# A change to a kernel

A Trainium2 kernel in raw Bass. Each change is traced through the code before it is run; then its result is given, and at the end why.

## The inputs

From the reference program:

~~~python
kernel_name = 'mk_pixart_seq_d1_seqx_r2_87c654'
~~~

The reference program's inputs, by name, type and shape:

~~~text
x: float32 [16, 224, 512]
cond_1024: float32 [16, 512]
ctx_1024: float32 [16, 750, 512]
L0_xcond_W_mod: float32 [512, 3072]
L0_xcond_b_mod: float32 [3072]
L0_xcond_W_qkv: float32 [512, 1536]
L0_xcond_b_qkv: float32 [1536]
L0_xcond_W_proj: float32 [512, 512]
L0_xcond_b_proj: float32 [512]
L0_xcond_W_qc: float32 [512, 512]
L0_xcond_b_qc: float32 [512]
L0_xcond_W_kvc: float32 [512, 1024]
L0_xcond_b_kvc: float32 [1024]
L0_xcond_W_cproj: float32 [512, 512]
L0_xcond_b_cproj: float32 [512]
L0_xcond_W_mlp1: float32 [512, 2048]
L0_xcond_b_mlp1: float32 [2048]
L0_xcond_W_mlp2: float32 [2048, 512]
L0_xcond_b_mlp2: float32 [512]
~~~

## The kernel

This version passes the check below. Parts that the changes do not touch are left out, as marked.

~~~python
from contextlib import ExitStack
import concourse.bass as bass
from concourse import mybir
ALU = mybir.AluOpType
ACT = mybir.ActivationFunctionType
F32 = mybir.dt.float32
F32R = mybir.dt.float32r
AX_X = mybir.AxisListType.X
P = 128
B, N, H = 16, 224, 512
S = 750
NH, HD = 16, 32
# ... lines 13 to 48 left out
def alloc(nc, ctx, phase):
    def sb(name, shape, dt=F32):
        return ctx.enter_context(nc.sbuf_tensor(f"{phase}_{name}", shape, dt))
    def ps(name, shape=(P, 512)):
        return ctx.enter_context(nc.psum_tensor(f"{phase}_{name}", list(shape), F32))
    sems = []
    def sem(name):
        sems.append(nc.alloc_semaphore(f"{phase}_{name}"))
        return sems[-1]
# ... lines 58 to 61 left out
    return sb, ps, sem
# ... lines 63 to 95 left out
        last = pool.memset(kst[j][TERMS * HD:TERMS * HD + 2].bitcast(F32), 1.0)
# ... lines 97 to 100 left out
def self_phase(nc, x, cond_t, w_mod, b_mod, w_qkv, b_qkv_t, w_proj, b_proj, w_qc, b_qc_t, gates, x1, qc, mod_t,
               context, w_kvc, b_kvc_t, wqkv, wqkv_raw, wkv, wkv_raw, c_in, seam, ident, neg_half, eps):
    with ExitStack() as ctx:
        sb, ps, sem = alloc(nc, ctx, "self")
# ... lines 105 to 127 left out
        psum = sb("psum", [QN, HPG + 1, N])
# ... lines 129 to 133 left out
        natq = [sb(f"natq_{s}", [P, KC, N], F32R) for s in "hl"]
# ... lines 135 to 141 left out
        seam.x_at, seam.kst_at, seam.qst_at, seam.qst_end = x_at, kst_at, qst_at, qst_end
        seam.free_at, seam.natq = prT_at, natq
        seam.room = Room(nc, "cross", prT_at, kst_at)
        seam.low = Room(nc, "cross", seam.spare_at, x_at)
        seam.kst = [room.take(f"kst{g}", [ROWS, HPG, S], F32R) for g, room in enumerate((seam.room, seam.low))]
        seam.qst = [seam.room.take(f"qst{g}", [ROWS, HPG, N], F32R) for g in range(2)]
        seam.nat_at = (qst_at - 4 * KC * S, qst_end - 4 * KC * S)
        seam.cT = [nc.alloc_sbuf_tensor_at(f"cross_cT_{s}", [P, KC, S], F32R, offset=at) for s, at in zip("hl", (x_at, kst_at))]
        seam.nat = [nc.alloc_sbuf_tensor_at(f"cross_nat_{s}", [P, KC, S], F32R, offset=at) for s, at in zip("hl", seam.nat_at)]
        seam.vt = nc.alloc_sbuf_tensor_at("cross_vt0", [SN, ST, H], F32, offset=qst_at)
        vt = sb("vt", [QN, 2, QT, H])
        ones = sb("ones", [QN, HD])
        ou = sb("ou", [P, N])
        nmax = sb("nmax", [QN, 2, HPG, QT])
# ... lines 156 to 161 stand in the diff
        ve1, ve2 = sb("ve1", [QN, QT]), sb("ve2", [QN, QT])
        rs1, rs2 = sb("rs1", [QN, QT]), sb("rs2", [QN, QT])
        nm1, nm2 = sb("nm1", [QN, QT]), sb("nm2", [QN, QT])
        st_c, mv_c = sb("st_c", [SN, ST, 6]), sb("mv_c", [SN, ST, 2])
# ... lines 166 to 172 stand in the diff
        x_loaded, res_loaded, gate_loaded = sem("x_loaded"), sem("res_loaded"), sem("gate_loaded")
        stats1, mvs1, vareps1, rstd1, nmr1, xhat1 = (sem(s) for s in ("stats1", "mvs1", "vareps1", "rstd1", "nmr1", "xhat1"))
        stats2, mvs2, vareps2, rstd2, nmr2, xhat2 = (sem(s) for s in ("stats2", "mvs2", "vareps2", "rstd2", "nmr2", "xhat2"))
        xT_ps, xT_v, xT_h, xT_l = sem("xT_ps"), sem("xT_v"), sem("xT_h"), sem("xT_l")
        k_ps, k_h, k_l = sem("k_ps"), sem("k_h"), sem("k_l")
        q_ps, q_h, q_l = sem("q_ps"), sem("q_h"), sem("q_l")
        c_ps, c_h, c_l = sem("c_ps"), sem("c_h"), sem("c_l")
        v_ps, v_done = sem("v_ps"), sem("v_done")
        k_stacked = [sem(f"k_stacked{p}") for p in range(2)]
        q_stacked = [sem(f"q_stacked{p}") for p in range(2)]
        first_q = [sem(f"first_q{j}") for j in range(HPG)]
        scored, maxed, m_h, m_ps, m_row, m_in = (sem(s) for s in ("scored", "maxed", "m_h", "m_ps", "m_row", "m_in"))
        turned, exped, p_summed, constant = (sem(s) for s in ("turned", "exped", "p_summed", "constant"))
# ... lines 186 to 205 left out
        MOD_BANK = (sc_ps[0], sc_ps[1], or_ps, pj_ps[1], pj_ps[0], pj_ps[1])
# ... lines 207 to 266 left out
        def tile_bank(o, t):
            return (st_ps + sc_ps)[t % 4] if o else pj_ps[t % 2]
# ... lines 269 to 272 left out
        def v_bank(t):
            return pj_ps[t % 2] if t in (2, 3) else sc_ps[t % 2]
# ... lines 275 to 289 left out
        def late(b, h, att, prv):
            if h >= LAG:
                return [(b, h - LAG)] if att else []
            return [(b.plus(-1), h - LAG + NH)] if prv else []
# ... lines 294 to 303 left out
        def _(sp):
# ... lines 305 to 331 left out
            def store_qc(b):
                sp.wait_ge(c_l, b.n(2, 2))
                for s in range(2):
                    sp.dma_start(qc[b.c, s].rearrange("(g p) n -> p g n", p=P), natq[s][:].bitcast(F32)).then_inc(qc_out, 16)
# ... lines 336 to 355 left out
            def body(b, att, nxt, prv, old):
# ... lines 357 to 382 left out
                if nxt:
                    stack(a, q_l, natq, qst, q_stacked, (0, 0, 1), early)
                if att:
                    place_maxima(b, 2)
                if nxt and b.c == 0:
                    stack(a, q_l, natq, qst, q_stacked, (0, 0, 1), range(2, HPG))
# ... lines 389 to 421 left out
            stack(Batch(0), q_l, natq, qst, q_stacked, (0, 0, 1))
# ... lines 423 to 425 left out
        def _(pe):
# ... lines 427 to 436 left out
            def channels(kind, o, c, m, w, first_chunk, src, done, halves=None):
                at = (first_chunk + m) * P
                for k in range(KC):
# ... lines 440 to 442 left out
                    last = product(pe, pj_ps[c][:, m * N:(m + 1) * N], (w[0][:, k, at:at + P], w[1][:, k, at:at + P]),
# ... lines 444 to 446 left out
            def tokens(kind, o, t, part, w, at, src, done):
                for k in range(2 * part, 2 * part + 2):
                    weights_ready(kind, t, part, o, k)
                    last = product(pe, pj_ps[t][0:QN, :], tuple(s[:, k, t * QN:(t + 1) * QN] for s in src),
# ... lines 451 to 588 left out
            def body(b, att, nxt, prv, old):
                for h in range(NH):
                    for o, l in late(b, h, att, prv):
# ... lines 592 to 622 left out
                    if b.c == 1 and h == 15:
                        pe.wait_ge(mlp_rows, 2)
                        turn_rows(pj_ps[1], lambda n, k: wm_mlp[0:B, n, 0, k * P:(k + 1) * P], mod_turned)
# ... lines 626 to 635 left out
            keep_warm(pe, pj_ps[0], ident, 16)
# ... lines 637 to 659 left out
        def _(dve):
# ... lines 661 to 673 left out
            def modulate(b, c):
# ... lines 675 to 678 left out
                for k in range(2):
                    m = 2 * c + k
                    last = dve.tensor_scalar(xv[:, m], bank[:, k * N:(k + 1) * N], mod_t[:, KC + m, b.c:b.c + 1],
                                             mod_t[:, m, b.c:b.c + 1], ALU.mult, ALU.add)
                last.then_inc(xT_v, 1)
            def lows(b, c, high, low, bias, first_chunk, dst):
                dve.wait_ge(high, b.n(2, c + 1))
                for m in range(2):
                    last = dve.scalar_tensor_tensor(out=dst[1][:, 2 * c + m], in0=pj_ps[c][:, m * N:(m + 1) * N],
                                                    scalar=bias[:, first_chunk + m:first_chunk + m + 1],
                                                    in1=dst[0][:, 2 * c + m].bitcast(F32), op0=ALU.add, op1=ALU.subtract)
                last.then_inc(low, 1)
            def add_bias(b, t):
# ... lines 692 to 695 left out
                dve.tensor_tensor(y[:, t], pj_ps[t][0:QN, :], bproj[:], ALU.add).then_inc(proj_done, 1)
            def low_o(b, g):
                dve.wait_ge(oT_h, b.n(KC, g + 1))
                dve.scalar_tensor_tensor(out=oT[1][:, g], in0=ou[:], scalar=bqkv[:, 2 * KC + g:2 * KC + g + 1],
                                         in1=oT[0][:, g].bitcast(F32), op0=ALU.add, op1=ALU.subtract).then_inc(oT_l, 1)
            def low_y(b, c):
                dve.wait_ge(yT_h, b.n(2, c + 1))
                dve.tensor_tensor(yT[1][:, 2 * c:2 * c + 2], tx_ps[:, 0:2 * N].rearrange("p (m n) -> p m n", m=2),
                                  yT[0][:, 2 * c:2 * c + 2].bitcast(F32), ALU.subtract).then_inc(yT_l, 1)
            def low_wkv(i):
                k, at = wkv_part(i)
                dve.wait_ge(wkv_h, i + 1)
                dve.tensor_tensor(wkv[1][:, k, at], wkv_raw[:, k, at], wkv[0][:, k, at].bitcast(F32), ALU.subtract).then_inc(wkv_l, 1)
# ... lines 709 to 720 left out
            def low_context(o, t):
# ... lines 722 to 725 left out
                dve.tensor_tensor(seam.cT[1][:, :, at], tile_bank(o, t)[:, 0:KC * SN].rearrange("p (k n) -> p k n", k=KC),
                                  seam.cT[0][:, :, at].bitcast(F32), ALU.subtract).then_inc(seam.cT_l, 1)
            def low_k(i):
                g, (c0, cn) = i // 2, KHALVES[i % 2]
                dve.wait_ge(seam.k_h, i + 1)
                dve.scalar_tensor_tensor(out=seam.nat[1][:, g, c0:c0 + cn], in0=k_bank(i)[:, 0:cn], scalar=seam.bkv[:, g:g + 1],
                                         in1=seam.nat[0][:, g, c0:c0 + cn].bitcast(F32), op0=ALU.add, op1=ALU.subtract).then_inc(seam.k_l, 1)
# ... lines 733 to 739 left out
            def split_maxima(b, g):
# ... lines 741 to 745 left out
                dve.tensor_tensor(mrow[1][:], turned, mrow[0][:].bitcast(F32), ALU.subtract).then_inc(m_row, 1)
# ... lines 747 to 753 left out
            def evict(kind, c, part, o):
                if kind == "k" and part == 1:
                    lows(o, c, k_h, k_l, bqkv, KC + 2 * c, nat)
                if kind == "q" and part == 1:
                    lows(o, c, q_h, q_l, bqs, 2 * c, natq)
                if kind == "c" and part == 1:
                    lows(o, c, c_h, c_l, bqcs, 2 * c, natq)
                if kind == "p" and part == 1:
                    add_bias(o, c)
            def body(b, att, nxt, prv, old):
                z, y2, far_b = b.plus(-1), b.plus(-2), b.plus(2)
                for h in range(NH):
                    if h % HPG == HPG - 1 and att:
                        split_maxima(b, h // HPG)
                    for f in fills(b, h, "kqcpv")[0:1]:
                        evict(*f)
# ... lines 770 to 773 left out
                    for f in fills(b, h, "kqcpv")[1:]:
                        evict(*f)
# ... lines 776 to 819 left out
            def low_w(i):
                raw, high, low, factor = CHUNKS[i]
                dve.wait_ge(w_h, i + 1)
                dve.scalar_tensor_tensor(out=low, in0=raw, scalar=factor, in1=high.bitcast(F32), op0=ALU.mult,
                                         op1=ALU.subtract).then_inc(w_l, 1)
            def first_rows(i, one):
                dve.wait_ge(mod_ps, i + 1)
                dve.scalar_tensor_tensor(out=vt[0:B, 0, i], in0=MOD_BANK[i][0:B, :], scalar=one, in1=bm[:, MOD[i] * H:(MOD[i] + 1) * H],
                                         op0=ALU.add, op1=ALU.add).then_inc(mod_rows, 1)
            def gate_rows(i):
                dve.wait_ge(mod_ps, i + 1)
                dve.wait_ge(bm_gates_in, 32)
                dve.tensor_tensor(wm_gates[0:B, i - 2, 0], MOD_BANK[i][0:B, :], bm_gates[i - 2][:], ALU.add).then_inc(rows_done, 1)
# ... lines 833 to 841 left out
            def keep_bias():
                dve.wait_ge(bm_turned, 1)
                dve.tensor_copy(bm_t[:, 0:KC], columns(st_ps[1])[:, 0:KC])
                dve.tensor_scalar(bm_t[:, KC:2 * KC], columns(st_ps[1])[:, KC:2 * KC], 1.0, None, ALU.add).then_inc(bm_kept, 1)
            def keep_modulation():
                dve.wait_ge(mod_turned, 2)
                dve.wait_ge(bm_kept, 1)
                dve.tensor_tensor(mod_t[:, 2 * KC:4 * KC], columns(pj_ps[1]), bm_t[:], ALU.add).then_inc(mod_done, 1)
            a = Batch(0)
            dve.wait_ge(exp_done, 1)
            dve.tensor_scalar(cond_d[:], cond_e[:], 1.0, None, ALU.add).then_inc(den_done, 1)
# ... lines 853 to 867 left out
            for c in range(2):
# ... lines 869 to 871 left out
                dve.tensor_tensor(xT[1][:, at], xv[:, at], xT[0][:, at].bitcast(F32), ALU.subtract).then_inc(xT_l, 1)
            dve.wait_ge(columns_in, 32)
            dve.tensor_scalar(bqs[:], bqkv[:, 0:KC], SCALE, None, ALU.mult)
            dve.tensor_scalar(bqcs[:], bqc[:], SCALE, None, ALU.mult).then_inc(bias_scaled, 1)
            dve.wait_ge(bias_scaled, 1)
            start = Batch(-1)
            for h in range(NH):
# ... lines 879 to 881 left out
                for f in fills(start, h, "kqcp"):
                    evict(*f)
# ... lines 884 to 888 left out
                    neg_mean(a.plus(1), mv1, rs1, nm1, rstd1, nmr1)
                if h in (7, 9):
                    modulate(a.plus(1), h // 2 - 3)
                if h == 8:
                    keep_bias()
            gate_rows(2)
            row_max(a, 0)
            bodies(body)
            last = Batch(B - 1)
            evict("c", 1, 1, last.plus(-1))
            low_y(last, 0)
            low_k(2 * KC - 1)
            low_y(last, 1)
            for t in range(ST - 1):
# ... lines 903 to 909 stand in the diff
                act.wait_ge(s_nmr, b.n(1, 1))
                act.activation(dst[:, t], src[:, t], ACT.Identity, bias=nm[:, t:t + 1], scale=rs[:, t:t + 1]).then_inc(s_out, 1)
            def high_wkv(i):
                k, at = wkv_part(i)
                act.wait_ge(wkv_in[i], 16)
                act.copy(wkv[0][:, k, at], wkv_raw[:, k, at]).then_inc(wkv_h, 1)
            def normalize_context(o, t):
                act.wait_ge(nmr_c, o + 1)
                act.activation(c_in[:, t], c_in[:, t], ACT.Identity, bias=nm_c[:, t:t + 1], scale=rs_c[:, t:t + 1]).then_inc(chat_c, 1)
            def high_context(o, t):
                act.wait_ge(seam.cT_ps, o * ST + t + 1)
                if o == 0 and t == 0:
                    act.wait_ge(v_ps, 2 * B)
                if o == 1 and t == 0:
# ... lines 924 to 937 left out
            def high_k(i):
# ... lines 939 to 943 left out
                act.activation(seam.nat[0][:, g, c0:c0 + cn], k_bank(i)[:, 0:cn], ACT.Identity, bias=seam.bkv[:, g:g + 1]).then_inc(seam.k_h, 1)
# ... lines 945 to 948 left out
            def highs(b, c, ready, high, bias, first_chunk, dst):
                act.wait_ge(ready, b.n(2, c + 1))
                for m in range(2):
                    last = act.activation(dst[0][:, 2 * c + m], pj_ps[c][:, m * N:(m + 1) * N], ACT.Identity,
                                          bias=bias[:, first_chunk + m:first_chunk + m + 1])
                last.then_inc(high, 1)
            def copy_v(b, t):
                act.wait_ge(v_ps, v_count(b, t))
                wait(act, pv_done, b.n(KC, -KC))
                act.copy(vt[:, b.par, t], pj_ps[t][0:QN, :]).then_inc(v_done, 1)
# ... lines 959 to 964 left out
            def high_o(b, g):
# ... lines 966 to 968 left out
                act.activation(oT[0][:, g], ou[:], ACT.Identity, bias=bqkv[:, 2 * KC + g:2 * KC + g + 1]).then_inc(oT_h, 1)
# ... lines 970 to 973 left out
            def evict(kind, c, part, o):
                if kind == "k" and part == 1:
                    if c == 0 and o.c == 0:
                        act.wait_ge(bias_scaled, 1)
                    if c == 0 and o.c > 0:
                        act.wait_ge(k_stacked[1 - o.par], o.plus(-1).pair(STACK, STACK))
                    highs(o, c, k_ps, k_h, bqkv, KC + 2 * c, nat)
                if kind == "q" and part == 1:
                    for j in range(HPG) if c == 0 and o.c == 1 else ():
                        act.wait_ge(first_q[j], 16 * TERMS)
                    if c == 0 and o.c > 1:
                        act.wait_ge(q_stacked[1 - o.par], q_count(o.plus(-1)))
                        wait(act, qc_out, o.n(32, -96))
                    highs(o, c, q_ps, q_h, bqs, 2 * c, natq)
                if kind == "c" and part == 1:
                    if c == 0:
                        near = min(o.c + 3, B - 1)
                        act.wait_ge(q_stacked[near % 2], q_count(Batch(near)))
                        wait(act, qc_out, o.n(32, 0))
                    highs(o, c, c_ps, c_h, bqcs, 2 * c, natq)
                if kind == "v" and part == 1:
                    copy_v(o, c)
            def body(b, att, nxt, prv, old):
                z, y2 = b.plus(-1), b.plus(-2)
                for h in range(NH):
                    for o, l in late(b, h, att, prv):
                        exps(o, l)
                    for f in fills(b, h, "kqvc"):
                        evict(*f)
# ... lines 1003 to 1036 left out
            def high_w(i):
                raw, high, _, factor = CHUNKS[i]
                act.wait_ge(w_in[i], 16)
                act.activation(high, raw, ACT.Identity, scale=factor).then_inc(w_h, 1)
# ... lines 1041 to 1052 left out
            for h in range(NH):
                for f in fills(start, h, "kqvc"):
                    evict(*f)
                if h in (3, 4):
                    apply_ln(a.plus(1), h - 3, x_in, x_in, rs1, nm1, nmr1, xhat1)
                if h in (13, 14):
                    high_x(a.plus(1), h - 13)
            bodies(body)
            last = Batch(B - 1)
            evict("c", 1, 1, last.plus(-1))
            highs_y(last, 0)
            high_k(2 * KC - 1)
            highs_y(last, 1)
            for t in range(ST - 1):
                high_context(1, t)
# ... lines 1068 to 1074 stand in the diff
                pool.wait_ge(s_mv, b.n(1, 1))
                pool.tensor_tensor(ve[:], mv[:, :, 1], eps[0:QN, 0:QT], ALU.add).then_inc(s_ve, 1)
                pool.wait_ge(s_ve, b.n(1, 1))
                pool.tensor_tensor(rs[:], ve[:], neg_half[0:QN, 0:QT], ALU.pow).then_inc(s_rstd, 1)
            def low_x(b, c):
                at = slice(2 * c, 2 * c + 2)
                pool.wait_ge(xT_h, b.n(2, c + 1))
                pool.tensor_tensor(xT[1][:, at], xv[:, at], xT[0][:, at].bitcast(F32), ALU.subtract).then_inc(xT_l, 1)
                pool.wait_ge(xT_l, b.n(2, c + 1))
            def sum_p(b, h):
                g, j = h // HPG, slot(h)
                pool.wait_ge(exped, b.n(NH, h + 1))
                wait(pool, sum_ps, b.n(KC, g if h % HPG else g - 1))
                wait(pool, p_summed, b.n(NH, h))
                pool.tensor_tensor(psum[:, j], prT[:, j, 0], prT[:, j, 1], ALU.add).then_inc(p_summed, 1)
            def residual(b, t):
# ... lines 1091 to 1093 left out
                pool.wait_ge(proj_done, b.n(2, t + 1))
                wait(pool, summed, b.n(2, t))
                pool.tensor_tensor(y[:, t], y[:, t], gate[:], ALU.mult).then_inc(gated, 1)
                pool.wait_ge(gated, b.n(2, t + 1))
                pool.tensor_tensor(y[:, t], y[:, t], x_res[:, t], ALU.add).then_inc(summed, 1)
            def inverse_std_context(o):
                pool.wait_ge(mvs_c, o + 1)
                wait(pool, chat_c, ST * o)
                pool.tensor_tensor(ve_c[:], mv_c[:, :, 1], eps[0:SN, 0:ST], ALU.add).then_inc(vareps_c, 1)
                pool.wait_ge(vareps_c, o + 1)
                pool.tensor_tensor(rs_c[:], ve_c[:], neg_half[0:SN, 0:ST], ALU.pow).then_inc(rstd_c, 1)
                pool.wait_ge(rstd_c, o + 1)
            def after_sums(b, h):
                wait(pool, p_summed, min(B * NH, b.n(NH, h + 1 - LAG)))
# ... lines 1108 to 1121 stand in the diff
                        low_x(far_b, 0)
                    if seam_step(b, h) in INVERSE_AT:
                        after_sums(b, h)
                        inverse_std_context(INVERSE_AT.index(seam_step(b, h)))
                    if h == 7 and far(b):
                        after_sums(b, h)
                        rstd(far_b, mv1, ve1, rs1, mvs1, vareps1, rstd1)
                        pool.wait_ge(rstd1, far_b.n(1, 1))
                    if b.c == B and h == 9:
                        pool.wait_ge(sum_ps, KC * B)
                        set_ones(pool, [seam.kst[0][:, j] for j in range(HPG)], seam.ones_set, 0)
                    if h in (12, 13) and prv:
                        after_sums(b, h)
                        residual(z, h - 12)
# ... lines 1136 to 1161 left out
BANKS = ("sc0", "sc1", "sc2", "even", "tr0", "tr1", "odd", "or")
# ... lines 1163 to 1167 left out
class First:
    def __init__(self, nc, sem, seam, low_at, wcp, mod_t, banks, pieces, x1, b_vc_t, b_cproj, b_mlp1_t):
# ... lines 1170 to 1190 left out
        self.turned = (banks[0], banks[1], banks[2], banks[6])
# ... lines 1192 to 1208 left out
def cross_phase(nc, ctx_in_dram, qc, o_dram, wkv, c_in, seam, pieces, ident, neg_half, eps, sems, banks, lead):
    sem = lambda name: sems(f"cross_{name}")
# ... lines 1211 to 1216 left out
    psum = seam.low.take("psum", [SN, HPG + 1, N])
# ... lines 1218 to 1236 left out
    lead.last = [prT[:, HPG], *(prT_last[:, j] for j in range(HPG - 1))]
    *sc_ps, even_ps, tr0_ps, tr1_ps, odd_ps, or_ps = banks
    tr_ps = (tr0_ps, tr1_ps)
    R0 = 256
    w_in = lead.w_in
    w_h, w_l, w1_l = lead.w_h, sem("w_l"), lead.w1_l
    c_loaded = [sem(f"c_loaded{t}") for t in range(ST)]
    stats_done, mvs, vareps, rstd, nmr, chat = (sem(s) for s in ("stats_done", "mvs", "vareps", "rstd", "nmr", "chat"))
    cT_ps, cT_h, cT_l = seam.cT_ps, seam.cT_h, seam.cT_l
    k_ps, k_h, k_l = seam.k_ps, seam.k_h, seam.k_l
    v_ps, v_done = seam.v_ps, seam.v_done
    k_stacked = seam.k_stacked + [sem(f"k_stacked{g}") for g in range(2, KC)]
    q_stacked = seam.q_stacked + [sem(f"q_stacked{g}") for g in range(2, KC)]
    k_last = sem("k_last")
# ... lines 1251 to 1256 stand in the diff
    UNITS = (((0, 0, SHALF[0], 0),), ((1, 0, SHALF[0], 0),), ((0, SHALF[0], SHALF[1], 0), (1, SHALF[0], SHALF[1], SHALF[1])))
    FILL = [[("k", 0, 0)], [("k", 0, 1)], [("k", 1, 0)], [("k", 1, 1)], [("k", 2, 0)], [("k", 2, 1)], [], [("v", 0)],
            [("k", 3, 0)], [("v", 1)], [("k", 3, 1), ("c", 0), ("c", 1)], [("v", 2), ("c", 2)], [("v", 3)], [("v", 4), ("c", 3)],
            [("c", 4)], [("v", 5), ("c", 5)]]
    PV_EARLY, TILE_EARLY = (6, 14), (("c", 0), ("c", 4))
    ORDER = [f for step in FILL for f in step]
    LAG = 6
    def last_step(b, h):
        return (b.c - (B - 1)) * NH + h
    CPROJ_AT = {11: 0, 12: 1, 13: 2, 14: 3}
    HIGH_O_AT, LOW_O_AT = {8: (2,), 9: (3,), 10: (0, 1)}, {8: (2,), 9: (3,), 10: (0, 1)}
    O_ORDER = (2, 3, 0, 1)
    HIGH_AT = {6: (0, 1), 7: (2, 3), 11: (4, 5), 12: (6, 7), 13: (8, 9), 14: (10, 11)}
# ... lines 1270 to 1317 left out
    def late(b, h, att, prv):
        if h >= LAG:
            return [(b, h - LAG)] if att else []
        return [(b.plus(-1), h - LAG + NH)] if prv else []
# ... lines 1322 to 1351 left out
    def sync(sp):
# ... lines 1353 to 1391 left out
        def body(b, att, nxt, prv):
            a = b.plus(1)
            for g in (2, 3, 0, 1):
# ... lines 1395 to 1401 left out
                    load_c(b.plus(3), t)
                if att:
                    place_maxima(b, (g + 2) % KC)
                if first(b) and g == 2:
                    stack_k(b, 3, range(2, HPG))
                if b.c == 1 and g == 1:
                    sp.dma_start(lead.bv[:], lead.b_vc_t).then_inc(lead.bv_in, 16)
                    sp.dma_start(lead.bcp[:], lead.b_cproj).then_inc(lead.bcp_in, 16)
                    sp.dma_start(lead.b1[:], lead.b_mlp1_t).then_inc(lead.b1_in, 16)
                if b.c == B - 1 and g == 3:
                    load_first_x()
                if b.c == B - 1:
                    load_pieces({2: range(0, 7), 3: range(7, 14), 0: range(14, len(pieces)), 1: ()}[g])
                for t in {0: (0, 1, 2), 1: (5,), 2: (), 3: ()}[g] if more(b) else ():
# ... lines 1416 to 1421 stand in the diff
        stack_k(Batch(0), 2)
        load_q(Batch(0), 3)
        sp.wait_ge(seam.qc_out, 32 * B)
        stack_k(Batch(0), 3, range(2))
        bodies(sp, body)
    def tensor(pe):
        def fill_(body_b, fill, halves=(0, 1)):
            kind, *where = fill
            b = body_b.plus(OF[kind])
            if 0 in halves:
                wait(pe, *bank_free(body_b, fill))
                wait(pe, m_row, body_b.n(KC, turns_before(fill)))
            if kind == "c":
                t, = where
# ... lines 1436 to 1465 left out
            if j == 0 and u == 0:
                pe.wait_ge(k_stacked[g], b.n(STACK, STACK // 2 if b.c == B - 1 and g == 3 else STACK))
            if j == 2 and u == 0 and b.c == B - 1 and g == 3:
                pe.wait_ge(k_last, STACK // 2)
                pe.wait_ge(q_stacked[g], b.n(QSTACK, QSTACK))
            wait(pe, maxed, b.n(NH * 3, h * 3 + u - 2))
            for t, c0, cn, at in UNITS[u]:
                last = pe.matmul(sc_ps[u][0:QN, at:at + cn], qst[g][0:TERMS * HD, j, t * QN:(t + 1) * QN],
                                 kst[g][j][0:TERMS * HD, c0:c0 + cn], start=True, stop=True)
            last.then_inc(scored[u], 1)
        def score_t(b, h, c):
            g, j = h // HPG, h % HPG
            if b.c == 0 and j == 0 and c == 0:
# ... lines 1479 to 1484 stand in the diff
                last = pe.matmul(bank(h, c)[0:SN, m * N:(m + 1) * N], kst[g][j][:, kt * SN:(kt + 1) * SN],
                                 qst[g][:, j, :], start=True, stop=True)
            last.then_inc(st_ps, 1)
        def pv(b, g):
            pe.wait_ge(exped, b.n(3 * NH, 3 * HPG * (g + 1)))
            if g == 0:
                pe.wait_ge(v_done, b.n(ST, ST))
            wait(pe, o_done, b.n(KC, g))
            for kt in range(ST):
                for j in range(HPG):
                    h = g * HPG + j
                    last = pe.matmul(or_ps[HD * j:HD * j + HD, 0:N], vt[b.par][:, kt, h * HD:h * HD + HD],
                                     prT[:, slot(h), kt], start=kt == 0, stop=kt == ST - 1)
# ... lines 1498 to 1548 left out
        def body(b, att, nxt, prv):
            a = b.plus(1)
            for h in range(NH):
                step = last_step(b, h)
                cproj_due, steady = CPROJ_AT.get(step), step < 0
                for o, l in late(b, h, att, prv):
# ... lines 1555 to 1563 left out
                for o, l in late(b, h, att, prv):
# ... lines 1565 to 1577 left out
                for o, l in late(b, h, att, prv):
# ... lines 1579 to 1602 left out
    def vector(dve):
# ... lines 1604 to 1620 left out
        def low(b, fill):
            kind, *where = fill
            at_b, b = b, b.plus(OF[kind])
            if kind == "c":
# ... lines 1625 to 1627 left out
                dve.tensor_tensor(cT[1][:, :, at], place(at_b, fill)[:, 0:KC * SN].rearrange("p (k n) -> p k n", k=KC),
                                  cT[0][:, :, at].bitcast(F32), ALU.subtract).then_inc(cT_l, 1)
            if kind == "k":
# ... lines 1631 to 1633 left out
                dve.scalar_tensor_tensor(out=nat[1][:, g, c0:c0 + cn], in0=place(at_b, fill)[:, 0:cn], scalar=bkv[:, g:g + 1],
                                         in1=nat[0][:, g, c0:c0 + cn].bitcast(F32), op0=ALU.add, op1=ALU.subtract).then_inc(k_l, 1)
# ... lines 1636 to 1643 left out
        def first_low_o(g):
            dve.wait_ge(lead.oT_h, O_ORDER.index(g) + 1)
            dve.scalar_tensor_tensor(out=lead.oT[1][:, g], in0=lead.o_raw[:, g], scalar=lead.bv[:, g:g + 1],
                                     in1=lead.oT[0][:, g].bitcast(F32), op0=ALU.add, op1=ALU.subtract).then_inc(lead.oT_l, 1)
        def first_residual(t):
            dve.wait_ge(lead.cp_ps, t + 1)
            dve.wait_ge(lead.x_biased, t + 1)
            dve.tensor_tensor(lead.x2[:, t], (even_ps, odd_ps)[t % 2][:], lead.x2[:, t], ALU.add).then_inc(lead.x2_done, 1)
# ... lines 1652 to 1660 left out
        def first_modulate(t):
            dve.wait_ge(lead.xT_ps, t + 1)
            for k in range(KC):
                for r0, r1, b in segments(t):
                    last = dve.tensor_scalar(lead.xv[k][:, t * P + r0:t * P + r1], lead.turned[t][:, k * P + r0:k * P + r1],
                                             lead.mod_t[:, KC + k, b:b + 1], lead.mod_t[:, k, b:b + 1], ALU.mult, ALU.add)
            last.then_inc(lead.xv_done, 1)
        def first_low_x():
            for k in range(KC):
                dve.wait_ge(lead.xT_h, k + 1)
                dve.tensor_tensor(lead.xT[1][:, k], lead.xv[k], lead.xT[0][:, k].bitcast(F32), ALU.subtract).then_inc(lead.xT_l, 1)
# ... lines 1672 to 1675 left out
        def split_maxima(b, g):
# ... lines 1677 to 1681 left out
            dve.tensor_tensor(mrow[1][:], turned, mrow[0][:].bitcast(F32), ALU.subtract).then_inc(m_row, 1)
# ... lines 1683 to 1717 left out
                    invert(o, g)
                for g in LOW_O_AT.get(step, ()):
                    first_low_o(g)
                if step in MODULATE_AT:
                    first_modulate(MODULATE_AT[step])
                if step == SPLIT_X_AT:
                    first_low_x()
                if far(b) and h in STATS_AT:
                    stats(b.plus(2), STATS_AT.index(h))
                if far(b) and h in (4, 9):
                    aggregate(b.plus(2), h // 6)
                if far(b) and h in (6, 10):
                    neg_mean(b.plus(2), h // 10)
# ... lines 1731 to 1736 stand in the diff
            if t % 3 == 0:
                act.wait_ge(nmr, here(b).n(2, t // 3 + 1))
            act.activation(c_in[:, t], c_in[:, t], ACT.Identity, bias=nm[:, t:t + 1], scale=rs[:, t:t + 1]).then_inc(chat, 1)
        def high(b, fill):
            kind, *where = fill
            at_b, b = b, b.plus(OF[kind])
            if kind == "c":
                t, = where
                act.wait_ge(cT_ps, b.n(ST, t + 1))
                wait(act, v_ps, b.n(ST, t + 1 - ST))
                wait(act, k_ps, b.n(2 * KC, 0 if t >= 4 else -1))
                act.copy(cT[0][:, :, t * SN:(t + 1) * SN], place(at_b, fill)[:, 0:KC * SN].rearrange("p (k n) -> p k n", k=KC)).then_inc(cT_h, 1)
            if kind == "k":
# ... lines 1750 to 1754 left out
                act.activation(nat[0][:, g, c0:c0 + cn], place(at_b, fill)[:, 0:cn], ACT.Identity, bias=bkv[:, g:g + 1]).then_inc(k_h, 1)
# ... lines 1756 to 1763 left out
        def first_high_o(g):
# ... lines 1765 to 1771 left out
            act.activation(lead.oT[0][:, g], lead.o_raw[:, g], ACT.Identity, bias=lead.bv[:, g:g + 1]).then_inc(lead.oT_h, 1)
        def first_ln(t):
            act.wait_ge(lead.nmr, t + 1)
            act.activation(lead.x2[:, GT + t], lead.x2[:, t], ACT.Identity, bias=lead.nm[:, t:t + 1],
# ... lines 1776 to 1795 left out
        def body(b, att, nxt, prv):
            for h in range(NH):
                for c in range(ST // 2):
# ... lines 1799 to 1802 left out
                    for o, l in late(b, h, att, prv):
                        exps(o, l, c)
                for f, o in fill_at(b, h, "kv") if h + 1 in PV_EARLY else ():
                    high(o, f)
                for f, o in fill_at(b, h, "c") if h not in PV_EARLY else ():
                    high(o, f)
                step = last_step(b, h)
                for i in HIGH_AT.get(step, ()):
                    high_piece(i)
                for g in HIGH_O_AT.get(step, ()):
                    first_high_o(g)
                if step in NORM_AT:
                    first_ln(NORM_AT[step])
                if step == SPLIT_X_AT:
                    first_high_x()
# ... lines 1818 to 1823 stand in the diff
            at = slice(3 * half, 3 * half + 3)
            pool.wait_ge(mvs, here(b).n(2, half + 1))
            pool.tensor_tensor(ve[:, at], mv[:, at, 1], eps[0:SN, 0:3], ALU.add).then_inc(vareps, 1)
            pool.wait_ge(vareps, here(b).n(2, half + 1))
            pool.tensor_tensor(rs[:, at], ve[:, at], neg_half[0:SN, 0:3], ALU.pow).then_inc(rstd, 1)
        def low_piece(i):
            pool.wait_ge(w_h, i + 1)
            pool.tensor_tensor(pieces[i][3], pieces[i][1], pieces[i][2].bitcast(F32), ALU.subtract).then_inc(w_l if i < KC else w1_l, 1)
        def first_bias_x(t):
            if t == 0:
                pool.wait_ge(lead.bcp_in, 16)
            pool.wait_ge(lead.first_x[t], 16)
            pool.tensor_tensor(lead.x2[:, t], lead.x2[:, t], lead.bcp[:], ALU.add).then_inc(lead.x_biased, 1)
        def first_inverse_std(t):
            pool.wait_ge(lead.mvs, t + 1)
            pool.tensor_tensor(lead.ve[:, t:t + 1], lead.mv[:, t, 1:2], eps[:, 0:1], ALU.add).then_inc(lead.vareps, 1)
# ... lines 1840 to 1851 left out
        def sum_p(b, h):
            g, j = h // HPG, slot(h)
            pool.wait_ge(exped, b.n(3 * NH, 3 * h + 3))
            wait(pool, sum_ps, b.n(KC, g if h % HPG else g - 1))
            wait(pool, p_summed, b.n(NH, h))
            pool.tensor_tensor(part[:], prT[:, j, 0:2], prT[:, j, 2:4], ALU.add).then_inc(pre_summed, 1)
            pool.wait_ge(pre_summed, b.n(2 * NH, 2 * h + 1))
            pool.tensor_tensor(part[:], part[:], prT[:, j, 4:6], ALU.add).then_inc(pre_summed, 1)
            pool.wait_ge(pre_summed, b.n(2 * NH, 2 * h + 2))
            pool.tensor_tensor(psum[:, j], part[:, 0], part[:, 1], ALU.add).then_inc(p_summed, 1)
        def body(b, att, nxt, prv):
            for h in range(NH):
                for o, g in late_group(b, h - 3, att, prv):
                    store(o, g)
                for o, l in late(b, h, att, prv):
                    if not whole(o, l):
                        sum_p(o, l)
# ... lines 1869 to 1884 left out
def mlp_phase(nc, x1, o_dram, pieces, w1, b_mlp1_t, w_mlp2, b_mlp2, seam, low_at, gates, out, ident, neg_half, eps, sems, banks, lead):
# ... lines 1886 to 1889 left out
    sem = lambda name: sems(f"mlp_{name}")
# ... lines 1891 to 1909 left out
    h_ps, a_ps, (c_ps, t_ps) = banks[:2], banks[2:6], banks[6:]
# ... lines 1911 to 2075 left out
    def vector(dve):
        def low_w2(m):
            dve.wait_ge(w2_h, m + 1)
            dve.tensor_tensor(w2[1][:, m], w2_raw[:, m], w2[0][:, m].bitcast(F32), ALU.subtract).then_inc(w2_l, 1)
# ... lines 2080 to 2091 left out
        def low_o(u):
            dve.wait_ge(oT_h, u + 1)
            for g in range(KC):
                last = dve.scalar_tensor_tensor(out=oT[1][:, g], in0=o_in[:, g], scalar=bv[:, g:g + 1],
                                                in1=oT[0][:, g].bitcast(F32), op0=ALU.add, op1=ALU.subtract)
            last.then_inc(oT_l, 1)
        def residual(u):
# ... lines 2099 to 2102 left out
            dve.tensor_tensor(tile(n, t), c_ps[:], x_in[:], ALU.add).then_inc(x2_done, 1)
            statistics(u)
            neg_mean(u)
        def modulate(u):
# ... lines 2107 to 2109 left out
            for k in range(KC):
                for r0, r1, b in segments(u):
                    last = dve.tensor_scalar(xv[:, k, t * P + r0:t * P + r1], t_ps[:, k * P + r0:k * P + r1],
                                             mod_t[:, KC + k, b:b + 1], mod_t[:, k, b:b + 1], ALU.mult, ALU.add)
            last.then_inc(xv_done, 1)
        def low_x(n):
            for k in range(KC):
                dve.wait_ge(xT_h, KC * n + k + 1)
                dve.tensor_tensor(xT[1][:, k], xv[:, k], xT[0][:, k].bitcast(F32), ALU.subtract).then_inc(xT_l, 1)
        def split_h(q):
# ... lines 2120 to 2126 left out
            dve.tensor_tensor(hT[1][:, q % GR], hv[:], hT[0][:, q % GR].bitcast(F32), ALU.subtract).then_inc(h_l, 1)
# ... lines 2128 to 2133 left out
        def add_bias(n):
            if n == 0:
                dve.wait_ge(b2_in, 16)
            for t in range(GT):
                dve.wait_ge(a_done, GT * n + t + 1)
                wait(dve, out_done, 16 * GT * n)
                dve.tensor_tensor(y(t), a_ps[t][:], b2[:], ALU.add).then_inc(y_done, 1)
        def last_result(t):
# ... lines 2142 to 2147 left out
            dve.tensor_tensor(y(t), y(t), tile(n, t), ALU.add).then_inc(last_summed, 1)
# ... lines 2149 to 2169 left out
    def scalar(act):
# ... lines 2171 to 2178 left out
        def high_o(u):
            act.wait_ge(o_loaded, 16 * (u + 1 - GT))
            wait(act, cp_ps, u)
            for g in range(KC):
                last = act.activation(oT[0][:, g], o_in[:, g], ACT.Identity, bias=bv[:, g:g + 1])
            last.then_inc(oT_h, 1)
        def apply_ln(u):
            n, t = u // GT, u % GT
            act.wait_ge(nmr, u + 1)
            act.activation(x_in[:], tile(n, t), ACT.Identity, bias=nm[:, t:t + 1], scale=rs[:, t:t + 1]).then_inc(xhat, 1)
# ... lines 2189 to 2194 left out
        def gelu(q):
# ... lines 2196 to 2198 left out
            act.activation(hv[:], h_ps[q % 2][:], ACT.Gelu_apprx_tanh, bias=b1[:, c:c + 1]).then_inc(h_act, 1)
# ... lines 2200 to 2215 left out
    def gpsimd(pool):
        def low_piece(i):
            pool.wait_ge(w_h, i + 1)
            pool.tensor_tensor(pieces[i][3], pieces[i][1], pieces[i][2].bitcast(F32), ALU.subtract).then_inc(w1_l, 1)
        def bias_x(u):
            pool.wait_ge(x_loaded, 16 * (u + 1 - GT))
            pool.tensor_tensor(x_in[:], x_in[:], bcp[:], ALU.add).then_inc(x_biased, 1)
        def inverse_std(u):
# ... lines 2224 to 2226 left out
            pool.tensor_tensor(ve[:, t:t + 1], mv[:, t, 1:2], eps[:, 0:1], ALU.add).then_inc(vareps, 1)
            pool.wait_ge(vareps, u + 1)
            pool.tensor_tensor(rs[:, t:t + 1], ve[:, t:t + 1], neg_half[:, 0:1], ALU.pow).then_inc(rstd, 1)
        def finish(n):
            for t in range(GT):
# ... lines 2232 to 2236 left out
                pool.tensor_tensor(y(t), y(t), tile(n, t), ALU.add).then_inc(summed, 1)
        def prepare_last(t):
# ... lines 2239 to 2243 left out
            pool.tensor_tensor(tile(n, t), tile(n, t), y(t), ALU.add).then_inc(x_prepared, 1)
# ... lines 2245 to 2254 left out
        pool.wait_ge(b2_in, 16)
        for t in range(GT):
            prepare_last(t)
    return sync, tensor, vector, scalar, gpsimd
def build(nc, x, context, cond_t, w_mod, b_mod, w_qkv, b_qkv_t, w_proj, b_proj, w_qc, b_qc_t, w_kvc, b_kvc_t,
          w_cproj, b_cproj, w_mlp1, b_mlp1_t, w_mlp2, b_mlp2, out):
    x1 = nc.dram_tensor("x1", (B, N, H), F32, kind="Internal").ap()
    qc = nc.dram_tensor("qc", (B, 2, H, N), F32, kind="Internal").ap()
    o_cross = nc.dram_tensor("o_cross", (H, B, N), F32, kind="Internal").ap()
    gates = nc.dram_tensor("gates", (2, B, H), F32, kind="Internal").ap()
    with ExitStack() as ctx:
        sb, ps, sem = alloc(nc, ctx, "shared")
        ident = sb("ident", [P, P])
# ... lines 2268 to 2273 stand in the diff
            return at
        def view(name, shape, dtype, at, words):
            return nc.alloc_sbuf_tensor_at(name, shape, dtype, offset=at + 4 * words)
        a = place("place_a", 2 * KC * 3 * H)
        wqkv = [view(f"self_wqkv_{s}", [P, KC, 3 * H], F32R, a, i * KC * 3 * H) for i, s in enumerate("hl")]
        wqkv_raw = view("self_wqkv_raw", [P, KC, 3 * H], F32, a, KC * 3 * H)
        wkv = [view(f"cross_wkv_{s}", [P, KC, 2 * H], F32R, a, i * KC * 2 * H) for i, s in enumerate("hl")]
        wkv_raw = view("cross_wkv_raw", [P, KC, 2 * H], F32, a, KC * 2 * H)
        c_in = view("cross_c_in", [SN, ST, H], F32, a, 2 * KC * 2 * H)
        wcp = [view(f"mlp_wcp_{s}", [P, KC, H], F32R, a, i * KC * H) for i, s in enumerate("hl")]
        wcp_raw = view("mlp_wcp_raw", [P, KC, H], F32, a, KC * H)
        w1_high = view("mlp_w1_h", [P, KC, MLP], F32R, a, 2 * KC * H)
        seam.spare_at = a + 4 * (2 * KC * 2 * H + ST * H)
        self_phase(nc, x, cond_t, w_mod, b_mod, w_qkv, b_qkv_t, w_proj, b_proj, w_qc, b_qc_t, gates, x1, qc, mod_t,
                   context, w_kvc, b_kvc_t, wqkv, wqkv_raw, wkv, wkv_raw, c_in, seam, ident, neg_half, eps)
        low_at = nc.sbuf_base
        places = (seam.x_at, seam.kst_at, *seam.nat_at)
        w1_raw = [view(f"mlp_w1_raw{k}", [P, MLP], F32, at, 0) for k, at in enumerate(places)]
        w1 = (w1_high, [view(f"mlp_w1_l{k}", [P, MLP], F32R, at, 0) for k, at in enumerate(places)])
        pieces = [(w_cproj[k * P:(k + 1) * P], wcp_raw[:, k], wcp[0][:, k], wcp[1][:, k]) for k in range(KC)]
        for j in range(MLP // H):
            at = slice(j * H, (j + 1) * H)
# ... lines 2296 to 2302 stand in the diff
                            sems, banks, lead)
            block = late.enter_context(nc.Block())
            block.sync(both(cross[0], mlp[0]))
            block.tensor(both(cross[1], mlp[1]))
            block.vector(both(cross[2], mlp[2]))
            block.scalar(both(cross[3], mlp[3]))
            block.gpsimd(both(cross[4], mlp[4]))
def kernel(x, cond_1024, ctx_1024, **weights):
    import numpy as np
    import concourse.bacc as bacc
    from concourse.bass_utils import run_bass_kernel_spmd
    w = {name.replace("L0_xcond_", ""): np.asarray(a) for name, a in weights.items()}
    def columns(v):
# ... lines 2316 to 2330 left out
~~~

## The check

Each version is built for the chip and then run in the instruction-level simulator with its race detector on. The run must end, and the outputs must be finite and agree with the reference within bounds. A version can fail by a data race, a semaphore race, a deadlock, NaN or inf, wrong values, a read of memory that it has not written, or a refusal by the build. The simulator fills memory that was never written with NaN and refuses most reads of bytes that still belong to an earlier tile.

## Change 1, to the kernel above

~~~diff
--- before.py
+++ after.py
@@ -156,6 +156,7 @@
         mrow = [sb(f"mrow_{s}", [HPG * QT, QN], F32R) for s in "hl"]
         rb = sb("rb", [P, N])
         bqs, bqcs = sb("bqs", [P, KC]), sb("bqcs", [P, KC])
+        seam.bqcs = bqcs
         st1, st2 = sb("st1", [QN, QT, 6]), sb("st2", [QN, QT, 6])
         turn = sb("turn", [1, 1])
         mv1, mv2 = sb("mv1", [QN, QT, 2]), sb("mv2", [QN, QT, 2])
@@ -166,7 +167,7 @@
         ve_c, rs_c, nm_c = sb("ve_c", [SN, ST]), sb("rs_c", [SN, ST]), sb("nm_c", [SN, ST])
         sc_ps = [ps(f"sc_ps{i}") for i in range(2)]
         st_ps = [ps(f"st_ps{i}") for i in range(2)]
-        pj_ps = [ps(f"pj_ps{i}") for i in range(2)]
+        pj_ps = [ps("pj_ps0"), seam.tr1_ps]
         tx_ps = ps("tx_ps")
         or_ps = ps("or_ps")
         R0 = 256
@@ -903,7 +904,6 @@
                 low_context(1, t)
             evict("c", 0, 1, last)
             low_context(1, ST - 1)
-            evict("c", 1, 1, last)
         @block.scalar
         def _(act):
             def apply_ln(b, t, src, dst, rs, nm, s_nmr, s_out):
@@ -1068,7 +1068,6 @@
             evict("c", 0, 1, last)
             high_context(1, ST - 1)
             load_context(2)
-            evict("c", 1, 1, last)
         @block.gpsimd
         def _(pool):
             def rstd(b, mv, ve, rs, s_mv, s_ve, s_rstd):
@@ -1108,14 +1107,17 @@
             def body(b, att, nxt, prv, old):
                 a, z, y2, far_b = b.plus(1), b.plus(-1), b.plus(-2), b.plus(2)
                 for h in range(NH):
+                    if h == 0 and b.c == B - 1:
+                        for o, l in late(b, h, att, prv):
+                            sum_p(o, l)
                     if h == 0 and old:
-                        after_sums(b, -1)
+                        after_sums(b, h if b.c == B - 1 else -1)
                         rstd(y2, mv2, ve2, rs2, mvs2, vareps2, rstd2)
                         pool.wait_ge(rstd2, y2.n(1, 1))
                     if h == 15 and far(b):
                         after_sums(b, 14)
                         low_x(far_b, 1)
-                    for o, l in late(b, h, att, prv):
+                    for o, l in late(b, h, att, prv) if h > 0 or b.c != B - 1 else ():
                         sum_p(o, l)
                     if h == 14 and far(b):
                         after_sums(b, h)
@@ -1251,6 +1253,7 @@
     scored = [sem(f"scored{u}") for u in range(3)]
     maxed, m_least, m_ps, m_h, m_row, m_in = (sem(s) for s in ("maxed", "m_least", "m_ps", "m_h", "m_row", "m_in"))
     st_ps, exped, pre_summed, p_summed, constant = (sem(s) for s in ("st_ps", "exped", "pre_summed", "p_summed", "constant"))
+    rest_h, rest_l = sem("rest_h"), sem("rest_l")
     pv_done, inverted = lead.pv_done, lead.inverted
     sum_ps, o_done, o_out = lead.sum_ps, lead.o_done, lead.o_out
     STACK, QSTACK = 16 * HPG * TERMS, 16 * TERMS
@@ -1416,6 +1419,7 @@
                     load_c(b.plus(3), t)
         def first(b):
             return isinstance(b.i, int) and b.c == 0
+        sp.wait_ge(rest_l, 1)
         for s in range(2):
             sp.dma_start(qc[B - 1, s].rearrange("(g p) n -> p g n", p=P), seam.natq[s][:].bitcast(F32)).then_inc(seam.qc_out, 16)
         load_q(Batch(0), 2)
@@ -1479,6 +1483,8 @@
                 pe.wait_ge(seam.ones_set, g + 1)
             if j == 0 and c == 0:
                 pe.wait_ge(m_in, b.n(32 * KC, 32 * (g + 1)))
+            if b.c == 0 and h == 0 and c == 0:
+                pe.wait_ge(rest_l, 1)
             wait(pe, exped, b.n(3 * NH, 3 * h + c - 1))
             for m in range(2):
                 kt = 2 * c + m
@@ -1731,6 +1737,11 @@
         dve.memset(ones[:], 1.0).then_inc(constant, 1)
         for u in range(3):
             row_max(Batch(0), 0, u)
+        dve.wait_ge(rest_h, 1)
+        for m in range(2):
+            last = dve.scalar_tensor_tensor(out=seam.natq[1][:, 2 + m], in0=tr1_ps[:, m * N:(m + 1) * N], scalar=seam.bqcs[:, 2 + m:3 + m],
+                                            in1=seam.natq[0][:, 2 + m].bitcast(F32), op0=ALU.add, op1=ALU.subtract)
+        last.then_inc(rest_l, 1)
         bodies(dve, body)
     def scalar(act):
         def apply_ln(b, t):
@@ -1818,6 +1829,9 @@
                     act.activation(lead.gelu_first[:], eps[0:1, 0:1], ACT.Gelu_apprx_tanh)
                 if far(b) and 8 <= h < 8 + ST:
                     apply_ln(b.plus(2), h - 8)
+        for m in range(2):
+            last = act.activation(seam.natq[0][:, 2 + m], tr1_ps[:, m * N:(m + 1) * N], ACT.Identity, bias=seam.bqcs[:, 2 + m:3 + m])
+        last.then_inc(rest_h, 1)
         bodies(act, body)
     def gpsimd(pool):
         def inverse_std(b, half):
@@ -2268,6 +2282,7 @@
         neg_half, eps = sb("neg_half", [P, 8]), sb("eps", [P, 8])
         mod_t = sb("mod_t", [P, 4 * KC, B])
         seam = Seam(sem, sb("bkv", [P, 2 * KC]))
+        seam.tr1_ps = ps("tr1_ps")
         def place(name, size):
             at = nc.sbuf_base
             ctx.enter_context(nc.sbuf_tensor(name, [P, size], F32))
@@ -2296,7 +2311,7 @@
             pieces += [(w_mlp1[k * P:(k + 1) * P, at], w1_raw[k][:, at], w1[0][:, k, at], w1[1][k][:, at]) for k in range(KC)]
         with ExitStack() as late:
             _, ps, sems = alloc(nc, late, "late")
-            banks = [ps(f"{name}_ps") for name in BANKS]
+            banks = [seam.tr1_ps if name == "tr1" else ps(f"{name}_ps") for name in BANKS]
             lead = First(nc, sems, seam, low_at, wcp, mod_t[:, 2 * KC:4 * KC], banks, len(pieces), x1, b_kvc_t[:, KC:2 * KC], b_cproj, b_mlp1_t)
             cross = cross_phase(nc, context, qc, o_cross, wkv, c_in, seam, pieces, ident, neg_half, eps, sems, banks, lead)
             mlp = mlp_phase(nc, x1, o_cross, pieces, w1, b_mlp1_t, w_mlp2, b_mlp2, seam, low_at, gates, out, ident, neg_half, eps,
~~~

### Trace

1. Hunks in order.
 - `seam.bqcs = bqcs`: exports a self-phase SBUF tensor, [P, KC].
 - `pj_ps = [ps("pj_ps0"), seam.tr1_ps]`: pj bank 1 is now a tensor of the outer context.
 - Two self tails (vector, scalar) lose `evict("c", 1, 1, last)`.
 - Pool self body: at b.c = B-1, h = 0 the late `sum_p` moves in front of the `old` rstd, and `after_sums` takes h instead of -1.
 - New semaphores `rest_h`, `rest_l`.
 - Sync waits `rest_l` before the last qc store.
 - `score_t` waits `rest_l` at batch 0, h 0, c 0.
 - Vector and scalar of the cross phase do the removed split from `tr1_ps`.
 - `seam.tr1_ps = ps("tr1_ps")`; `banks` reuses it.

2. Is there PSUM room, and do banks keep their pairing? Self: sc 2 + st 2 + pj0 + tx + or = 7, plus tr1 = 8. Late: 7 of BANKS plus tr1 = 8. Each tensor is [P, 512] F32, one 2 KiB bank, and there are 8. If banks are handed out in order, the old self order was sc0, sc1, st0, st1, pj0, pj1, tx, or, against late sc0, sc1, sc2, even, tr0, tr1, odd, or; so pj1 and tr1 already met. With tr1 first, the other seven still pair in order. It fits, and `tr1_ps` holds what pj1 held.

3. Does the moved arithmetic match the removed one? Old `highs(o, 1, c_ps, c_h, bqcs, 2, natq)` for m = 0, 1 read `pj_ps[1][:, m*N:(m+1)*N]`, bias `bqcs[:, 2+m:3+m]`, to `natq[0][:, 2+m]`. The new ACT loop has the same slices. Old `lows` used `dst[1][:, 2+m]`, op0 add, op1 subtract, in1 the high part; the new one is identical. Columns 0:448 lie within 512. The VectorE operation has one PSUM tensor input and one SBUF input, which is legal, and the outputs are F32R in SBUF as before. Values agree.

4. Which waits left with the block? ACT `act.wait_ge(c_ps, 2*B)` and DVE `wait_ge(c_h, 2*B)`. The latter becomes `rest_h`. The former has no successor: the ACT read of `tr1_ps` waits for nothing printed. The read stands in a later Block than the self-phase matmul. The old cross phase issued the qc store of `seam.natq` with no printed wait for c_l, although DVE wrote natq last of all in the self phase; and the self contexts free memory that the late phase reuses. So the Block end must order the phases, whatever its unseen form; the new read rests on the same boundary.

5. Does any self wait now starve? c_h and c_l end at 2B-1. Printed waits: `store_qc(b)` with `b.n(2, 2)`; for the last batch that store stands in the cross phase as the `qc[B - 1, s]` copy. A PE reuse of pj1 after that product would need an eviction, yet the removed call was the last operation on both DVE and ACT tails, so no later eviction existed. Hidden PE and SP tail lines could wait for 2B, but nothing printed does.

6. Overwriting natq chunks 2 and 3 early? The `c == 0` branch keeps `q_stacked[near % 2]` and `qc_out` waits, and the call `evict("c", 0, 1, last)` stays in both tails. Those run before the late block, so the earlier readers are done.

7. Cross phase by hand. ACT: two activations, `rest_h` = 1, no wait before. DVE: `row_max(Batch(0), 0, u)` for u = 0..2, then `wait_ge(rest_h, 1)`, two operations, `rest_l` = 1 on the second; DVE is FIFO, so the first is complete too. SP: `wait_ge(rest_l, 1)`, stores, loads. Cycle? row_max needs scored[u] for head 0, that is k_stacked[0], a seam semaphore; the printed SP lines after the wait handle groups 2 and 3 only (`load_q(Batch(0), 2)`, `stack_k(Batch(0), 2)`). Head 0 therefore needs nothing behind the SP wait. `place_maxima(b, 0)` is in the SP body, after it, and DVE's `split_maxima` in its body also comes after. No cycle.

8. Can PE write tr1 before DVE has read it? Transposed scores use `bank(h, c)`; the first, b 0 h 0 c 0, waits `rest_l`, and every later one on the in-order queue is behind it. Could a fill at h 0, or a turn of maxima, use tr1 earlier? `place` and the turn bank are hidden; a turn needs DVE's maxima, and fill banks carry the names even and odd. A fill before score_t on tr1 is not shown. ACT and DVE reads of the bank are ordered by `rest_h`, so no collision between them. The next exps write elsewhere.

9. Are bqcs bytes intact? DVE wrote them in the self phase (`bias_scaled`). Their tensor dies with the self context, and late tensors may lie on it. Printed rooms are `Room(prT_at, kst_at)` and `Room(spare_at, x_at)`, while views start at x_at, kst_at, qst_at, with nat ending at qst_end. bqcs is taken after natq and vt. Whether kst and qst precede it is in left-out lines, but their base variables exist by the `seam.x_at` line, before bqcs; with a rising allocator bqcs lies above qst_end, outside these ranges. vt0 takes 6*512*4 = 12288 bytes from qst_at; nat needs 12000 ending at qst_end, and whether vt0 stays below qst_end turns on the left-out qst size. `stack_k(Batch(0), 3, ...)` comes after `qc_out` 32*B, so a kst on natq is ordered after rest. Early writers such as `dve.memset(ones[:], 1.0)` and the row_max output take hidden addresses. This is the open risk.

10. Pool move. At b.c = 15, h = 0: late gives (14, 16-LAG); sum_p brings p_summed to 16*15 - LAG + 1. `after_sums(b, 0)` waits `b.n(NH, 1 - LAG)`, the same number, so it is met by its own increment. The guard `h > 0 or b.c != B - 1` skips just that repeat; at b.c = B it still runs. sum_p needs exped of that head, the first thing ACT does at h 0, before anything that uses rstd2 of y2 in that body. DVE's neg_mean order is hidden, but the head's scores were issued earlier. No cycle appears.

11. Names: `seam`, `tr1_ps` (unpacked from banks), `mybir` enums and `ps` all exist where used; `rest_h` and `rest_l` are set once each and only waited at 1, so no semaphore ambiguity.

12. Weighing: arithmetic, banks, counts and waits agree. The riskiest access is ACT's read of `seam.bqcs` and `tr1_ps` at the start of the late block; the `rest_l` wait in `score_t` closes the bank. Should it fail, a data race on bqcs would come first. The forecast is a pass.

Verdict before the run: it passes the check (chance of passing: 71 in 100).

### Result

The version passed the check. It also gave the right result on a Trainium2 chip.

## Why change 1 passed

A near version read memory that it had not written, or went out of bounds:

~~~text
RuntimeError: Attempt to read data for psum tensor late_tr1_ps (id: 14) accessed memory that's potentially conflicting with
  - self_pj_ps1 (line 53, 
~~~

From that version to this one:

~~~diff
--- before.py
+++ after.py
@@ -168,5 +168,5 @@
         sc_ps = [ps(f"sc_ps{i}") for i in range(2)]
         st_ps = [ps(f"st_ps{i}") for i in range(2)]
-        pj_ps = [ps(f"pj_ps{i}") for i in range(2)]
+        pj_ps = [ps("pj_ps0"), seam.tr1_ps]
         tx_ps = ps("tx_ps")
         or_ps = ps("or_ps")
@@ -2283,4 +2283,5 @@
         mod_t = sb("mod_t", [P, 4 * KC, B])
         seam = Seam(sem, sb("bkv", [P, 2 * KC]))
+        seam.tr1_ps = ps("tr1_ps")
         def place(name, size):
             at = nc.sbuf_base
@@ -2311,5 +2312,5 @@
         with ExitStack() as late:
             _, ps, sems = alloc(nc, late, "late")
-            banks = [ps(f"{name}_ps") for name in BANKS]
+            banks = [seam.tr1_ps if name == "tr1" else ps(f"{name}_ps") for name in BANKS]
             lead = First(nc, sems, seam, low_at, wcp, mod_t[:, 2 * KC:4 * KC], banks, len(pieces), x1, b_kvc_t[:, KC:2 * KC], b_cproj, b_mlp1_t)
             cross = cross_phase(nc, context, qc, o_cross, wkv, c_in, seam, pieces, ident, neg_half, eps, sems, banks, lead)
~~~

The easiest place to break is the PSUM bank that carries the last projection across the phase boundary. The self phase's matmuls leave it in `pj_ps[1]`. The removed `evict("c", 1, 1, last)` calls now happen in the cross phase, as an `act.activation` and a `dve.scalar_tensor_tensor` reading `tr1_ps`.

The line that keeps this right is `pj_ps = [ps("pj_ps0"), seam.tr1_ps]`, with `seam.tr1_ps = ps("tr1_ps")` taken in the outer context and `banks` reusing that object. Writer and readers then name one tensor that lives through both phases.

In the near version `banks` made its own `tr1` tensor. The message reports a read of `late_tr1_ps` "potentially conflicting with" `self_pj_ps1`: bytes that still belonged to an earlier tensor, even though the bank was the same. The deciding rule is the check's refusal of such a read, shown by the message.

Within the cross phase, `rest_h` orders the ScalarE read before the VectorE read. `pe.wait_ge(rest_l, 1)` in `score_t` holds back the first transposed scores, and `sp.wait_ge(rest_l, 1)` holds back the store of `seam.natq`. Removing any of these was not run.

The trace in hindsight. Step 2 decided it: it saw that the product stays in one bank which both phases reach as `tr1_ps`. It stopped at the bank address, though, and did not say that a read through a second tensor name, over bytes that still belong to the earlier tensor, is refused, which is what separates the near version.

Step 9's doubt over `bqcs` and step 4's over the missing `c_ps` wait are settled for the simulator by the pass. Steps 4, 5, 8 and 9 rested partly on left-out lines: the Block end, the tails, `bank` and `place`, and the SBUF layout.

To carry over. When a change moves the read of a PSUM result past the end of the phase that wrote it, check that writer and reader use one tensor object that outlives both phases, not merely the same bank, and that the bank's next writer waits for the moved read.
